# A change to a kernel

A Trainium2 kernel in raw Bass. Each change is traced through the code before it is run; then its result is given, and at the end why.

## The inputs

From the reference program:

~~~python
kernel_name = 'mk_macaron_d1_jaxref_r2_2e8390'
~~~

The reference program's inputs, by name, type and shape:

~~~text
L0_attn_x: float32 [8, 2048, 512]
L0_attn_x_proj_w: float32 [96, 512]
L0_attn_x_proj_b: float32 [96]
L0_attn_dt_proj_w: float32 [512, 64]
L0_attn_dt_proj_b: float32 [512]
L0_attn_A_log: float32 [512, 16]
L0_ffn_W_r: float32 [512, 512]
L0_ffn_W_k: float32 [512, 512]
L0_ffn_W_v: float32 [512, 512]
L0_ffn_mu_r: float32 [512]
L0_ffn_mu_k: float32 [512]
~~~

## The kernel

This version passes the check below.

~~~python
from contextlib import ExitStack
import concourse.bass as bass
from concourse import mybir
F32 = mybir.dt.float32
ALU = mybir.AluOpType
ACT = mybir.ActivationFunctionType
P = 128
T = 512
TT = T // P
D = 512
DG = D // P
N = 16
RANK = 64
PROJ = RANK + 2 * N
EPS = 1e-5
RING = 4
BG = 1
H_DEEP = 3
DBX_DEEP = 3
W_DEEP = 2
PER_BATCH = 4
WEIGHTS_LOADED = 16 * 11
AHEAD = 1
SUM_LATER = 6
WEIGH_LATER = 6
BEGUN_LATER = 4
STORE_AT = 6
LOAD_AT = 6
LN_LATER = 11
PHASES = 4 * N
def some(piece, lag, *ks):
    return [(piece, k, lag) for k in ks]
ORDER = (some("K1", 0, 0, 1, 2, 3)
         + some("R1", 0, 0, 1, 2)
         + some("V1", 0, 0)
         + some("R1", 0, 3)
         + some("T2", 2, 0, 1, 2)
         + some("V1", 0, 1, 2)
         + some("T2", 2, 3)
         + some("V1", 0, 3)
         + some("K2", 2, 0, 1, 2, 3)
         + some("R2", 2, 0)
         + some("Z", 0, 0, 1, 2, 3)
         + some("R2", 2, 1)
         + some("P", 0, 0)
         + some("R2", 2, 2)
         + some("C", 0, 0)
         + some("D", 0, 0, 1, 2, 3)
         + some("V2", 2, 0)
         + some("R2", 2, 3)
         + some("T1", -1, 0)
         + some("V2", 2, 1)
         + some("T1", -1, 1, 2, 3)
         + some("V2", 2, 2, 3))
PE_COST = {"T": 0.5, "Z": 0.7, "C": 0.3, "V": 0.7, "D": 0.8}
PE_STEPS = {"T": 1, "Z": 1, "K": DG, "R": DG, "V": DG, "P": DG, "C": 1, "D": 1}
ACT_STEPS = {"T": 2, "Z": 1, "K": 2, "R": 1, "V": 0, "P": 2, "C": 1, "D": 1}
LATER = dict(T=0, Z=1, K=1, R=1, V=0, P=1, C=0, D=1, mix=1)
SOFTPLUS_LATER = 1
STATS_SLOT = 10
KIND = {"1": 0, "2": 1, "Z": 2}
LAGS = range(-1, 4)
SPLIT = 16
def tiles_on_vector(m):
    return 2 if m < SPLIT else 1
def tile_of(unit):
    m, q = divmod(unit, TT)
    return (0, 2, 1, 3)[q] if m < SPLIT else q
def on_vector(unit):
    return tile_of(unit) < tiles_on_vector(unit // TT)
SUMS, WEIGHED = (sum(on_vector(u) == own for u in range(4 * N)) for own in (True, False))
def read_of(unit):
    return sum(on_vector(u) == on_vector(unit) for u in range(unit + 1))
def timetable():
    pe, act, dve = ([[] for _ in range(PHASES)] for _ in range(3))
    pool = [[] for _ in range(N)]
    begun_at, filled_at, read_at, normed_at = {}, {}, {}, {}
    steps = [(lag, p, k, s) for p, k, lag in ORDER for s in range(PE_STEPS[p[0]])]
    costs = [PE_COST.get(p[0], 1.0) for _, p, _, _ in steps]
    for r, (lag, p, k, s) in enumerate(steps):
        phase = int(PHASES * sum(costs[:r]) / sum(costs))
        pe[phase].append((lag, p, k, s))
        begun_at.setdefault((p, k), lag * PHASES + phase)
        filled_at[p, k] = lag * PHASES + phase
    in_turn = sorted(filled_at, key=lambda piece: filled_at[piece] % PHASES)
    def place(table, at, *what, most=3):
        while len(table[at % PHASES]) >= most:
            at += 1
        table[at % PHASES].append((at // PHASES,) + what)
        return at
    def give_pool(at, what, k):
        slot = at // 4 + DBX_DEEP - 1
        pool[slot % N].append((slot // N, what, k, 0))
        return 4 * (slot - DBX_DEEP + 2) - 1
    for p, k in in_turn:
        at = filled_at[p, k] + LATER[p[0]]
        for s in range(ACT_STEPS[p[0]]):
            at = place(act, at + (p[0] == "K" and s >= 1), p, k, s)
        read_at[p, k] = at
        if (p, k) == ("D", DG - 1):
            at += SOFTPLUS_LATER
            act[at % PHASES].insert(0, (at // PHASES, "L", 0, 0))
    for p, k in in_turn:
        if p[0] == "T":
            for s in range(2):
                read_at[p, k] = place(dve, read_at[p, k] + LATER["mix"] * (s == 0), p, k, s)
        if p[0] == "V":
            at = place(dve, max(filled_at[p, k], read_at["R" + p[1], k]) + LATER["V"], p, k, 0)
            read_at[p, k] = give_pool(at, "A" + p[1], k)
    for kind, at in (("2", 2 * PHASES + LN_LATER), ("Z", read_at["V1", TT - 1] + 1), ("1", -PHASES + 4 * STATS_SLOT)):
        for s in range(TT + 1):
            if kind == "Z" and s < TT:
                at = read_at["V1", s] + 1
            at = place(dve, at, "S" + kind, 0, s)
        at = give_pool(at, "N" + kind, 0) + 2
        for s in range(TT):
            at = place(act, at, "N" + kind, 0, s, most=2)
        normed_at[kind] = at
    check_order(begun_at, filled_at, read_at, normed_at)
    return pe, act, dve, pool
def check_order(begun_at, filled_at, read_at, normed_at):
    for piece in ("T1", "T2", "Z"):
        kind = piece[-1]
        assert begun_at[piece, 0] > normed_at[kind], (piece, begun_at[piece, 0], normed_at[kind])
    for before, after, wrap in (("T2", "Z", 2), ("Z", "1", 1), ("T1", "2", -2)):
        gap = normed_at[after] - TT - filled_at[before, DG - 1] + wrap * PHASES
        assert gap > 0, (before, after, gap)
    for which in "12":
        assert begun_at["K" + which, 0] > max(read_at["T" + which, g] for g in range(DG)), ("K", which)
        assert begun_at["V" + which, 0] > max(read_at["K" + which, g] for g in range(DG)), ("V", which)
    assert begun_at["P", 0] > max(read_at["Z", g] for g in range(DG))
    assert filled_at["C", 0] > read_at["P", 0]
    flat = [(p, k) for p, k, _ in ORDER]
    for new, old in zip(flat, flat[-RING:] + flat[:-RING]):
        begun = begun_at[new] % PHASES
        read = filled_at[old] % PHASES + read_at[old] - filled_at[old]
        assert begun + PHASES * (filled_at[old] % PHASES > begun) >= read - 1, (new, old)
class Step:
    def __init__(self, i, chunks):
        self.i, self.chunks = i, chunks
    def has(self, lag):
        return 0 <= self.i - lag < self.chunks
    def due(self, entries):
        return [(p, k, s, self.i - lag) for lag, p, k, s in entries if self.has(lag)]
def bank_table(chunks):
    table = {}
    for i in range(-1, chunks + 3):
        for piece, k, lag in ORDER:
            if 0 <= i - lag < chunks:
                table[i - lag, piece, k] = len(table)
    return table
def macaron_kernel(nc, x, ident, wr_t, wk_t, wv_t, mu_r, mu_k, xp_t, xp_b, dt_t, dt_b, a_log, scratch, out):
    chunks = x.shape[0]
    fills = bank_table(chunks)
    pe_share, act_share, dve_share, pool_share = timetable()
    assert chunks % PER_BATCH == 0 and chunks >= 8
    with ExitStack() as ctx:
        def sb(name, shape):
            return ctx.enter_context(nc.sbuf_tensor(name, shape, F32))
        def ps(name, shape):
            return ctx.enter_context(nc.psum_tensor(name, shape, F32))
        def sem(name):
            return ctx.enter_context(nc.semaphore(name))
        eye = sb("eye", [P, P])
        w_r = sb("w_r", [P, DG, D])
        w_k = sb("w_k", [P, DG, D])
        w_v = sb("w_v", [P, DG, D])
        w_x = sb("w_x", [P, DG, PROJ])
        w_dt = sb("w_dt", [RANK + 1, D])
        b_x = sb("b_x", [PROJ, 1])
        mu = sb("mu", [P, 2, DG])
        one_mu = sb("one_mu", [P, 2, DG])
        neg_a = sb("neg_a", [P, DG, N])
        zero = sb("zero", [P, 2, DG])
        eps = sb("eps", [P, TT])
        minus_half = sb("minus_half", [P, TT])
        minus_one = sb("minus_one", [P, TT])
        ones = sb("ones", [P, DG])
        xs = sb("xs", [P, RING, TT, D])
        xn = sb("xn", [P, TT, D])
        mixed = sb("mixed", [P, 2, DG, T + 1])
        carry = sb("carry", [P, 2, 2, DG])
        key = sb("key", [P, DG, T])
        gate = sb("gate", [P, TT, D])
        z_t = sb("z_t", [P, DG, T])
        dt_r = sb("dt_r", [RANK + 1, T])
        bc_t = sb("bc_t", [2 * N, T])
        bc_tok = sb("bc_tok", [P, 2, TT, 2 * N])
        dt = sb("dt", [P, 2, DG, T])
        u = sb("u", [P, DG, T])
        b_all = sb("b_all", [P, 2, BG, T])
        dbx = sb("dbx", [P, DBX_DEEP, DG, T])
        h = sb("h", [P, H_DEEP, DG, T])
        weighed = sb("weighed", [P, W_DEEP, TT - 1, D])
        state = sb("state", [P, N, DG])
        stats = sb("stats", [P, 3, TT, 6])
        mean_var = sb("mean_var", [P, 3, TT, 2])
        rstd = sb("rstd", [P, 3, TT])
        shift = sb("shift", [P, 3, TT])
        spare = sb("spare", [P, 1])
        ring = ps("ring", [P, RING, 512])
        dec = ps("dec", [P, 2, 512])
        h_tok = ps("h_tok", [P, 2, 512])
        weights_in = sem("weights_in")
        consts = sem("consts")
        a_exp = sem("a_exp")
        x_in = [sem(f"x_in{b}") for b in range(RING)]
        stored = sem("stored")
        scratch_in = sem("scratch_in")
        b_in = [sem(f"b_in{b}") for b in range(2)]
        filled = sem("filled")
        done = [sem(f"done{b}") for b in range(RING)]
        bn_done = [sem(f"bn_done{k}") for k in range(3)]
        stats_ready = [sem(f"stats_ready{k}") for k in range(3)]
        small = [sem(f"small{k}") for k in range(3)]
        normed = [sem(f"normed{k}") for k in range(3)]
        turned = sem("turned")
        carried = sem("carried")
        squared = sem("squared")
        x_added = sem("x_added")
        dt_ready = sem("dt_ready")
        u_ready = sem("u_ready")
        dbx_ready = sem("dbx_ready")
        saved = sem("saved")
        dec_ready = sem("dec_ready")
        scanned = sem("scanned")
        h_turned = sem("h_turned")
        summed = sem("summed")
        weighed_done = sem("weighed_done")
        landed = sem("landed")
        def after(value):
            return value if value > 0 else None
        def ffn_number(kind, j):
            if kind == 0:
                return j if j <= 2 else 2 * j - 2
            return min(2 * j + 3, chunks + j)
        def bank(j, piece, k):
            return fills[j, piece, k] % RING
        def bank_filled(it, j, piece, k):
            return filled, after(fills[j, piece, k] + 1)
        def read_through(it, j, piece, k):
            b = bank(j, piece, k)
            return done[b], after(fills[j, piece, k] // RING + 1)
        def transposed_before(it, phase):
            last = 0
            for i in (it.i - 1, it.i):
                for entries in pe_share[:phase if i == it.i else PHASES]:
                    for lag, piece, k, _ in entries:
                        if piece[0] in "TZ" and (i - lag, piece, k) in fills:
                            last = fills[i - lag, piece, k] + 1
            return last
        def program(eng, body):
            for i in range(-1, chunks + 3):
                body(Step(i, chunks))
        block = ctx.enter_context(nc.Block())
        @block.sync
        def _(sp):
            for dst, src in ((eye[:], ident), (mu[:, 0], mu_r), (mu[:, 1], mu_k), (b_x[:], xp_b),
                             (neg_a[:], a_log), (w_k[:], wk_t), (w_r[:], wr_t), (w_v[:], wv_t), (w_x[:], xp_t),
                             (w_dt[0:RANK, :], dt_t), (w_dt[RANK:RANK + 1, :], dt_b)):
                sp.dma_start(dst, src).then_inc(weights_in, 16)
            def load_b(j, group):
                half = group % 2
                rows = scratch[j % 2, BG * group:BG * (group + 1), :].unsqueeze(0).broadcast_to([P, BG, T])
                sp.dma_start(b_all[:, half], rows).then_inc(b_in[half], 16)
            def dram_chunk(tensor, j):
                return tensor[j].rearrange("(t p) d -> p t d", p=P)
            def body(it):
                for group in range(2, N // BG):
                    if group == STORE_AT and it.has(3):
                        j = it.i - 3
                        sp.wait_ge(x_added, TT * (ffn_number(1, j) + 1))
                        sp.dma_start(dram_chunk(out, j), xs[:, j % RING]).then_inc(stored, 16)
                    if group == LOAD_AT and it.has(-1):
                        j = it.i + 1
                        if it.has(3):
                            sp.wait_ge(stored, 16 * (it.i - 2))
                        sp.dma_start(xs[:, j % RING], dram_chunk(x, j)).then_inc(x_in[j % RING], 16)
                    if it.has(1):
                        sp.wait_ge(dbx_ready, after(N * (it.i - 1) + BG * (group - 1)))
                        load_b(it.i - 1, group)
                if it.has(0):
                    j = it.i
                    sp.wait_ge(*read_through(it, j, "P", 0))
                    sp.dma_start(scratch[j % 2, 0:N // 2], bc_t[0:N // 2, :]).then_inc(scratch_in, 16)
                    if (at := after(N * j - BG)) is not None:
                        sp.wait_ge(dbx_ready, at)
                    sp.dma_start(scratch[j % 2, N // 2:N], bc_t[N // 2:N, :]).then_inc(scratch_in, 16)
                    sp.wait_ge(scratch_in, after(32 * (j + 1)))
                    load_b(j, 0)
                    if (at := after(N * j)) is not None:
                        sp.wait_ge(dbx_ready, at)
                    load_b(j, 1)
            program(sp, body)
            sp.wait_ge(stored, 16 * chunks)
        @block.gpsimd
        def _(pool):
            pool.memset(zero[:], 0.0)
            pool.memset(eps[:], EPS)
            pool.memset(minus_half[:], -0.5)
            pool.memset(minus_one[:], -1.0)
            pool.memset(ones[:], 1.0)
            pool.memset(mixed[:, :, :, T:T + 1], 0.0)
            pool.wait_ge(weights_in, WEIGHTS_LOADED)
            pool.tensor_scalar(one_mu[:], mu[:], -1.0, 1.0, ALU.mult, ALU.add)
            pool.tensor_scalar(w_v[:], w_v[:], 0.25, None, ALU.mult).then_inc(consts, 1)
            pool.wait_ge(a_exp, 1)
            pool.tensor_scalar(neg_a[:], neg_a[:], -1.0, None, ALU.mult).then_inc(consts, 1)
            def scale_and_shift(it, j, kind):
                pool.wait_ge(stats_ready[kind], after(TT * (j + 1)))
                if (at := after(TT * j)) is not None:
                    pool.wait_ge(normed[kind], at)
                pool.tensor_tensor(rstd[:, kind], mean_var[:, kind, :, 1], eps[:], ALU.add).then_inc(
                    small[kind], 1)
                pool.tensor_tensor(shift[:, kind], mean_var[:, kind, :, 0], minus_one[:], ALU.mult).then_inc(
                    small[kind], 1)
                pool.wait_ge(small[kind], after(4 * j + 2))
                pool.tensor_tensor(rstd[:, kind], rstd[:, kind], minus_half[:], ALU.pow).then_inc(small[kind], 1)
                pool.wait_ge(small[kind], after(4 * j + 3))
                pool.tensor_tensor(shift[:, kind], shift[:, kind], rstd[:, kind], ALU.mult).then_inc(
                    small[kind], 1)
            def add(it, j, which, t):
                pool.wait_ge(*read_through(it, j, "V" + which, t))
                pool.tensor_tensor(xs[:, j % RING, t], xs[:, j % RING, t], gate[:, t], ALU.add).then_inc(
                    x_added, 1)
            def driving_terms(it, j):
                if (at := after(N * j)) is not None:
                    pool.wait_ge(dbx_ready, at)
                for g in range(DG):
                    if g == 0:
                        pool.wait_ge(dt_ready, j + 1)
                    pool.tensor_tensor(u[:, g], dt[:, j % 2, g], z_t[:, g], ALU.mult).then_inc(u_ready, 1)
            def save_state(j, n):
                pool.tensor_tensor(state[:, n, :], h[:, (N * j + n) % H_DEEP, :, T - 1], ones[:],
                                   ALU.mult).then_inc(saved, 1)
            def drive(it, j, n):
                if (at := after(DG * (N * j + n - DBX_DEEP + 1))) is not None:
                    pool.wait_ge(scanned, at)
                    save_state(*divmod(N * j + n - DBX_DEEP, N))
                if n == 0:
                    pool.wait_ge(u_ready, after(DG * (j + 1)))
                if n % BG == 0:
                    group = n // BG
                    pool.wait_ge(b_in[group % 2], after(16 * (N // BG // 2 * j + group // 2 + 1)))
                b_n = b_all[:, (n // BG) % 2, n % BG].unsqueeze(1).broadcast_to([P, DG, T])
                pool.tensor_tensor(dbx[:, (N * j + n) % DBX_DEEP], u[:], b_n, ALU.mult).then_inc(dbx_ready, 1)
            def accumulate(j, m):
                k, first = N * j + m, tiles_on_vector(m)
                pool.wait_ge(weighed_done, WEIGHED * j + read_of(TT * m + TT - 1))
                if m == SPLIT and m > 0:
                    pool.wait_ge(summed, SUMS * j + read_of(TT * m - 2))
                if k > 0:
                    pool.wait_ge(landed, 16 * k)
                pool.dma_start(xs[:, j % RING, first:TT], weighed[:, k % W_DEEP, first - 1:TT - 1],
                               accum_op=ALU.add).then_inc(landed, 16)
            def body(it):
                for slot in range(N):
                    if it.has(1):
                        drive(it, it.i - 1, slot)
                    for what, k, _, j in it.due(pool_share[slot]):
                        if what[0] == "A":
                            add(it, j, what[1], k)
                        if what[0] == "N":
                            scale_and_shift(it, j, KIND[what[1]])
                    j, m = divmod(N * (it.i - 1) + slot - BEGUN_LATER, N)
                    if 0 <= j < chunks:
                        accumulate(j, m)
                if it.has(0):
                    driving_terms(it, it.i)
            program(pool, body)
        @block.scalar
        def _(act):
            act.wait_ge(weights_in, WEIGHTS_LOADED)
            act.activation(neg_a[:], neg_a[:], ACT.Exp).then_inc(a_exp, 1)
            act.wait_ge(consts, 3)
            def decay(it, j, unit):
                n, g = unit // DG, unit % DG
                if n == 0:
                    act.wait_ge(dt_ready, j + 1)
                if (at := after(N * DG * j + unit - 1)) is not None:
                    act.wait_ge(scanned, at)
                act.activation(dec[:, unit % 2], dt[:, j % 2, g], ACT.Exp,
                               scale=neg_a[:, g, n:n + 1]).then_inc(dec_ready, 1)
            def first_x_prev(it, j, kind):
                q = ffn_number(kind, j)
                if kind == 0:
                    before = 1 if j > 2 else 0
                else:
                    before = 0 if j + 2 < chunks else 1
                if (at := after(DG * q)) is not None:
                    act.wait_ge(turned, at)
                act.copy(carry[:, before], mixed[:, :, :, T]).then_inc(carried, 1)
                act.wait_ge(carried, after(2 * q + 1))
                act.copy(mixed[:, :, :, 0], zero[:] if j % PER_BATCH == 0 else carry[:, kind]).then_inc(carried, 1)
                act.wait_ge(carried, after(2 * q + 2))
            def read_bank(it, j, piece, k, step):
                b = bank(j, piece, k)
                src, free, what = ring[:, b], done[b], piece[0]
                if step == 0:
                    if what == "Z" and k == 0:
                        if (at := after(DG * j)) is not None:
                            act.wait_ge(u_ready, at)
                    if what == "P":
                        if (at := after(32 * j)) is not None:
                            act.wait_ge(scratch_in, at)
                    if what == "C":
                        if (at := after(SUMS * (j - 1))) is not None:
                            act.wait_ge(summed, at)
                    act.wait_ge(*bank_filled(it, j, piece, k))
                    if what == "T" and k == 0:
                        first_x_prev(it, j, KIND[piece[1]])
                if what == "T":
                    ins = act.activation(mixed[:, step, k, 1:T + 1], src, ACT.Copy,
                                         scale=one_mu[:, step, k:k + 1])
                    if step == 1:
                        ins.then_inc(turned, 1)
                elif what == "K" and step == 0:
                    act.activation(key[:, k], src, ACT.Relu).then_inc(free, 1)
                elif what == "K":
                    act.wait_ge(*read_through(it, j, piece, k))
                    act.activation(key[:, k], key[:, k], ACT.Square).then_inc(squared, 1)
                elif what == "R":
                    if (at := after(TT * (ffn_number(KIND[piece[1]], j) - 1) + k + 1)) is not None:
                        act.wait_ge(x_added, at)
                    act.activation(gate[:, k], src, ACT.Tanh, scale=0.5).then_inc(free, 1)
                elif what == "Z":
                    act.copy(z_t[:, k], src).then_inc(free, 1)
                elif what == "P" and step == 0:
                    act.activation(dt_r[0:RANK, :], src[0:RANK], ACT.Identity, bias=b_x[0:RANK])
                elif what == "P":
                    act.activation(bc_t[:], src[RANK:PROJ], ACT.Identity, bias=b_x[RANK:PROJ]).then_inc(free, 1)
                elif what == "C":
                    act.copy(bc_tok[:, j % 2], src[:, 0:TT * 2 * N].rearrange("p (t c) -> p t c", t=TT)).then_inc(
                        free, 1)
                elif what == "D":
                    act.copy(dt[:, j % 2, k], src).then_inc(free, 1)
            def weigh(it, j, unit):
                m, t = unit // TT, tile_of(unit)
                k = N * j + m
                if read_of(unit) == 1:
                    act.wait_ge(*read_through(it, j, "C", 0))
                act.wait_ge(h_turned, N * TT * j + unit + 1)
                if k >= W_DEEP:
                    act.wait_ge(landed, 16 * (k - W_DEEP + 1))
                act.activation(weighed[:, k % W_DEEP, t - 1], h_tok[:, unit % 2], ACT.Copy,
                               scale=bc_tok[:, j % 2, t, N + m:N + m + 1]).then_inc(weighed_done, 1)
            def step_sizes(it, j):
                for g in range(DG):
                    act.wait_ge(*read_through(it, j, "D", g))
                act.activation(dt[:, j % 2], dt[:, j % 2], ACT.Softplus).then_inc(dt_ready, 1)
            def normalize(it, j, kind, t, phase):
                if t == 0:
                    act.wait_ge(small[kind], after(4 * (j + 1)))
                    if (at := after(transposed_before(it, phase))) is not None:
                        act.wait_ge(filled, at)
                act.activation(xn[:, t], xs[:, j % RING, t], ACT.Identity, scale=rstd[:, kind, t:t + 1],
                               bias=shift[:, kind, t:t + 1]).then_inc(normed[kind], 1)
            def body(it):
                for phase in range(PHASES):
                    if phase + AHEAD < PHASES and it.has(1):
                        decay(it, it.i - 1, phase + AHEAD)
                    if phase + AHEAD >= PHASES and it.has(0):
                        decay(it, it.i, phase + AHEAD - PHASES)
                    if not on_vector((phase - WEIGH_LATER) % PHASES):
                        if phase >= WEIGH_LATER and it.has(1):
                            weigh(it, it.i - 1, phase - WEIGH_LATER)
                        if phase < WEIGH_LATER and it.has(2):
                            weigh(it, it.i - 2, phase - WEIGH_LATER + PHASES)
                    for piece, k, step, j in it.due(act_share[phase]):
                        if piece == "L":
                            step_sizes(it, j)
                        elif piece[0] == "N":
                            normalize(it, j, KIND[piece[1]], step, phase)
                        else:
                            read_bank(it, j, piece, k, step)
            program(act, body)
        @block.vector
        def _(dve):
            dve.memset(dt_r[RANK:RANK + 1, :], 1.0).then_inc(consts, 1)
            dve.wait_ge(consts, 3)
            def scan(it, j, n, g):
                unit = n * DG + g
                if g == 0:
                    dve.wait_ge(dbx_ready, after(N * j + n + 1))
                    if (at := after(TT * (N * j + n - H_DEEP + 1))) is not None:
                        dve.wait_ge(h_turned, at)
                    if (at := after(N * j + n - H_DEEP + 1)) is not None:
                        dve.wait_ge(saved, at)
                dve.wait_ge(dec_ready, after(N * DG * j + unit + 1))
                dve.tensor_tensor_scan(h[:, (N * j + n) % H_DEEP, g], dec[:, unit % 2],
                                       dbx[:, (N * j + n) % DBX_DEEP, g],
                                       0.0 if j % PER_BATCH == 0 else state[:, n, g:g + 1],
                                       ALU.mult, ALU.add).then_inc(scanned, 1)
            def sum_column(it, j, unit):
                m, t = unit // TT, tile_of(unit)
                if unit == 0:
                    dve.wait_ge(*read_through(it, j, "C", 0))
                    dve.wait_ge(normed[2], after(TT * (j + 1)))
                dve.wait_ge(h_turned, N * TT * j + unit + 1)
                if m > 0:
                    dve.wait_ge(summed, SUMS * j + read_of(TT * (m - 1) + 2 * t))
                dve.scalar_tensor_tensor(
                    out=xs[:, j % RING, t], in0=h_tok[:, unit % 2], scalar=bc_tok[:, j % 2, t, N + m:N + m + 1],
                    in1=xs[:, j % RING, t], op0=ALU.mult, op1=ALU.add).then_inc(summed, 1)
            def statistics(it, j, kind, step):
                if step == 0 and kind == 0:
                    dve.wait_ge(x_in[j % RING], after(16 * (j // RING + 1)))
                if step == 0 and kind == 1:
                    dve.wait_ge(summed, SUMS * (j + 1))
                if step == tiles_on_vector(N - 1) and kind == 1:
                    dve.wait_ge(landed, 16 * N * (j + 1))
                if step < TT and kind == 2:
                    dve.wait_ge(x_added, after(TT * ffn_number(0, j) + step + 1))
                if step < TT:
                    if (at := after(TT * j)) is not None:
                        dve.wait_ge(stats_ready[kind], at)
                    dve.bn_stats(stats[:, kind, step], xs[:, j % RING, step]).then_inc(bn_done[kind], 1)
                else:
                    if (at := after(4 * j)) is not None:
                        dve.wait_ge(small[kind], at)
                    dve.wait_ge(bn_done[kind], after(TT * (j + 1)))
                    dve.memset(spare[:], 0.0)
                    for t in range(TT):
                        dve.bn_aggr(mean_var[:, kind, t], stats[:, kind, t]).then_inc(stats_ready[kind], 1)
            def mix(it, j, piece, k, step):
                kind, b = KIND[piece[1]], bank(j, piece, k)
                dve.wait_ge(turned, after(DG * ffn_number(kind, j) + k + 1))
                dst = mixed[:, step, k, 0:T]
                ins = dve.scalar_tensor_tensor(out=dst, in0=ring[:, b], scalar=mu[:, step, k:k + 1], in1=dst,
                                               op0=ALU.mult, op1=ALU.add)
                if step == 1:
                    ins.then_inc(done[b], 1)
            def gate_value(it, j, which, k):
                b = bank(j, "V" + which, k)
                dve.wait_ge(*bank_filled(it, j, "V" + which, k))
                dve.wait_ge(*read_through(it, j, "R" + which, k))
                dve.scalar_tensor_tensor(out=gate[:, k], in0=gate[:, k], scalar=1.0, in1=ring[:, b],
                                         op0=ALU.add, op1=ALU.mult).then_inc(done[b], 1)
            def body(it):
                for phase in range(PHASES):
                    n, unit = phase // 4, phase % 4
                    if it.has(1):
                        scan(it, it.i - 1, n, unit)
                    if on_vector((phase - SUM_LATER) % PHASES):
                        if phase >= SUM_LATER and it.has(1):
                            sum_column(it, it.i - 1, phase - SUM_LATER)
                        if phase < SUM_LATER and it.has(2):
                            sum_column(it, it.i - 2, phase - SUM_LATER + PHASES)
                    for piece, k, step, j in it.due(dve_share[phase]):
                        if piece[0] == "S":
                            statistics(it, j, KIND[piece[1]], step)
                        if piece[0] == "T":
                            mix(it, j, piece, k, step)
                        if piece[0] == "V":
                            gate_value(it, j, piece[1], k)
            program(dve, body)
        @block.tensor
        def _(pe):
            pe.wait_ge(weights_in, WEIGHTS_LOADED)
            pe.wait_ge(consts, 3)
            def turn_h(it, j, unit):
                m, t = unit // TT, tile_of(unit)
                if t == 0:
                    pe.wait_ge(scanned, DG * (N * j + m + 1))
                before, old = (j, unit - 2) if unit >= 2 else (j - 1, unit - 2 + PHASES)
                if before >= 0 and on_vector(old):
                    pe.wait_ge(summed, SUMS * before + read_of(old))
                if before >= 0 and not on_vector(old):
                    pe.wait_ge(weighed_done, WEIGHED * before + read_of(old))
                for g in range(DG):
                    ins = pe.transpose(h_tok[:, unit % 2, g * P:(g + 1) * P],
                                       h[:, (N * j + m) % H_DEEP, g, t * P:(t + 1) * P], eye[:])
                ins.then_inc(h_turned, 1)
            def operands(piece, k, step):
                c = step
                cols = slice(k * P, (k + 1) * P)
                if piece[0] == "K":
                    return w_k[:, c, cols], mixed[:, 1, c, 0:T]
                if piece[0] == "R":
                    return mixed[:, 0, c, cols], w_r[:, c]
                if piece[0] == "V":
                    return key[:, c, cols], w_v[:, c]
                return w_x[:, c], z_t[:, c]
            def fill_bank(it, j, piece, k, step):
                f, b = fills[j, piece, k], bank(j, piece, k)
                what, dst = piece[0], ring[:, bank(j, piece, k)]
                cols = slice(k * P, (k + 1) * P)
                if step == 0:
                    if (at := after(f // RING)) is not None:
                        pe.wait_ge(done[b], at)
                    if what in "TZ":
                        pe.wait_ge(normed[KIND[piece[-1]]], after(TT * (j + 1)))
                    if what == "K" and k == 0:
                        pe.wait_ge(*read_through(it, j, "T" + piece[1], DG - 1))
                    if what == "V" and k == 0:
                        pe.wait_ge(squared, after(DG * (ffn_number(KIND[piece[1]], j) + 1)))
                    if what == "P":
                        pe.wait_ge(*read_through(it, j, "Z", DG - 1))
                    if what == "C":
                        pe.wait_ge(*read_through(it, j, "P", 0))
                if what in "TZ":
                    for t in range(TT):
                        ins = pe.transpose(dst[:, t * P:(t + 1) * P], xn[:, t, cols], eye[:])
                elif what == "C":
                    for t in range(TT):
                        ins = pe.matmul(dst[:, t * 2 * N:(t + 1) * 2 * N], bc_t[:, t * P:(t + 1) * P],
                                        eye[0:2 * N, 0:2 * N], start=True, stop=True)
                elif what == "D":
                    ins = pe.matmul(dst, w_dt[:, cols], dt_r[:], start=True, stop=True)
                else:
                    stationary, moving = operands(piece, k, step)
                    ins = pe.matmul(dst[0:PROJ] if what == "P" else dst, stationary, moving,
                                    start=(step == 0), stop=(step == PE_STEPS[what] - 1))
                if step == PE_STEPS[what] - 1:
                    ins.then_inc(filled, 1)
            def body(it):
                for phase in range(PHASES):
                    if phase >= SUM_LATER and it.has(1):
                        turn_h(it, it.i - 1, phase - SUM_LATER)
                    if phase < SUM_LATER and it.has(2):
                        turn_h(it, it.i - 2, phase - SUM_LATER + PHASES)
                    for piece, k, step, j in it.due(pe_share[phase]):
                        fill_bank(it, j, piece, k, step)
            program(pe, body)
def kernel(L0_attn_x, L0_attn_x_proj_w, L0_attn_x_proj_b, L0_attn_dt_proj_w, L0_attn_dt_proj_b, L0_attn_A_log,
           L0_ffn_W_r, L0_ffn_W_k, L0_ffn_W_v, L0_ffn_mu_r, L0_ffn_mu_k):
    import concourse.bacc as bacc
    import numpy as np
    from concourse.bass_utils import run_bass_kernel_spmd
    def rows(w):
        w = np.asarray(w)
        return np.ascontiguousarray(w.reshape(-1, P, w.shape[1]).transpose(1, 0, 2))
    x = np.asarray(L0_attn_x)
    batch, length, _ = x.shape
    assert length == 4 * T
    arrays = {
        "x": np.ascontiguousarray(x.reshape(batch * length // T, T, D)),
        "ident": np.eye(P, dtype=np.float32),
        "wr_t": rows(np.asarray(L0_ffn_W_r).T),
        "wk_t": rows(np.asarray(L0_ffn_W_k).T),
        "wv_t": rows(np.asarray(L0_ffn_W_v).T),
        "mu_r": np.ascontiguousarray(np.asarray(L0_ffn_mu_r).reshape(DG, P).T),
        "mu_k": np.ascontiguousarray(np.asarray(L0_ffn_mu_k).reshape(DG, P).T),
        "xp_t": rows(np.asarray(L0_attn_x_proj_w).T),
        "xp_b": np.ascontiguousarray(np.asarray(L0_attn_x_proj_b).reshape(PROJ, 1)),
        "dt_t": np.ascontiguousarray(np.asarray(L0_attn_dt_proj_w).T),
        "dt_b": np.ascontiguousarray(np.asarray(L0_attn_dt_proj_b).reshape(1, D)),
        "a_log": rows(np.asarray(L0_attn_A_log)),
    }
    nc = bacc.Bacc("TRN2", target_bir_lowering=False, num_devices=1)
    args = {name: nc.dram_tensor(f"in_{name}", a.shape, mybir.dt.from_np(a.dtype), kind="ExternalInput").ap()
            for name, a in arrays.items()}
    scratch = nc.dram_tensor("scratch_b", (2, N, T), F32, kind="Internal").ap()
    out = nc.dram_tensor("out_y", arrays["x"].shape, F32, kind="ExternalOutput").ap()
    macaron_kernel(nc, **args, scratch=scratch, out=out)
    got = run_bass_kernel_spmd(nc, [{f"in_{name}": a for name, a in arrays.items()}], core_ids=[0])
    return got.results[0]["out_y"].reshape(batch, length, D)
~~~

## The check

Each version is built for the chip and then run in the instruction-level simulator with its race detector on. The run must end, and the outputs must be finite and agree with the reference within bounds. A version can fail by a data race, a semaphore race, a deadlock, NaN or inf, wrong values, a read of memory that it has not written, or a refusal by the build. The simulator fills memory that was never written with NaN and refuses most reads of bytes that still belong to an earlier tile.

## Change 1, to the kernel above

~~~diff
--- before.py
+++ after.py
@@ -19,7 +19,8 @@
 DBX_DEEP = 3
 W_DEEP = 2
 PER_BATCH = 4
-WEIGHTS_LOADED = 16 * 11
+FIRST_LOADED = 16 * 3
+WEIGHTS_LOADED = 16 * 6
 AHEAD = 1
 SUM_LATER = 6
 WEIGH_LATER = 6
@@ -201,7 +202,11 @@
         ring = ps("ring", [P, RING, 512])
         dec = ps("dec", [P, 2, 512])
         h_tok = ps("h_tok", [P, 2, 512])
+        first_in = sem("first_in")
+        w_k_in = sem("w_k_in")
+        w_r_in = sem("w_r_in")
         weights_in = sem("weights_in")
+        one_mu_ready = sem("one_mu_ready")
         consts = sem("consts")
         a_exp = sem("a_exp")
         x_in = [sem(f"x_in{b}") for b in range(RING)]
@@ -255,27 +260,33 @@
         block = ctx.enter_context(nc.Block())
         @block.sync
         def _(sp):
-            for dst, src in ((eye[:], ident), (mu[:, 0], mu_r), (mu[:, 1], mu_k), (b_x[:], xp_b),
-                             (neg_a[:], a_log), (w_k[:], wk_t), (w_r[:], wr_t), (w_v[:], wv_t), (w_x[:], xp_t),
+            def dram_chunk(tensor, j):
+                return tensor[j].rearrange("(t p) d -> p t d", p=P)
+            def load_x(j):
+                sp.dma_start(xs[:, j % RING], dram_chunk(x, j)).then_inc(x_in[j % RING], 16)
+            load_x(0)
+            for dst, src in ((eye[:], ident), (mu[:, 0], mu_r), (mu[:, 1], mu_k)):
+                sp.dma_start(dst, src).then_inc(first_in, 16)
+            sp.dma_start(w_k[:], wk_t).then_inc(w_k_in, 16)
+            sp.dma_start(w_r[:], wr_t).then_inc(w_r_in, 16)
+            for dst, src in ((w_v[:], wv_t), (b_x[:], xp_b), (neg_a[:], a_log), (w_x[:], xp_t),
                              (w_dt[0:RANK, :], dt_t), (w_dt[RANK:RANK + 1, :], dt_b)):
                 sp.dma_start(dst, src).then_inc(weights_in, 16)
             def load_b(j, group):
                 half = group % 2
                 rows = scratch[j % 2, BG * group:BG * (group + 1), :].unsqueeze(0).broadcast_to([P, BG, T])
                 sp.dma_start(b_all[:, half], rows).then_inc(b_in[half], 16)
-            def dram_chunk(tensor, j):
-                return tensor[j].rearrange("(t p) d -> p t d", p=P)
             def body(it):
                 for group in range(2, N // BG):
                     if group == STORE_AT and it.has(3):
                         j = it.i - 3
                         sp.wait_ge(x_added, TT * (ffn_number(1, j) + 1))
                         sp.dma_start(dram_chunk(out, j), xs[:, j % RING]).then_inc(stored, 16)
-                    if group == LOAD_AT and it.has(-1):
+                    if group == LOAD_AT and it.has(-1) and it.i >= 0:
                         j = it.i + 1
                         if it.has(3):
                             sp.wait_ge(stored, 16 * (it.i - 2))
-                        sp.dma_start(xs[:, j % RING], dram_chunk(x, j)).then_inc(x_in[j % RING], 16)
+                        load_x(j)
                     if it.has(1):
                         sp.wait_ge(dbx_ready, after(N * (it.i - 1) + BG * (group - 1)))
                         load_b(it.i - 1, group)
@@ -301,11 +312,13 @@
             pool.memset(minus_one[:], -1.0)
             pool.memset(ones[:], 1.0)
             pool.memset(mixed[:, :, :, T:T + 1], 0.0)
-            pool.wait_ge(weights_in, WEIGHTS_LOADED)
-            pool.tensor_scalar(one_mu[:], mu[:], -1.0, 1.0, ALU.mult, ALU.add)
-            pool.tensor_scalar(w_v[:], w_v[:], 0.25, None, ALU.mult).then_inc(consts, 1)
-            pool.wait_ge(a_exp, 1)
-            pool.tensor_scalar(neg_a[:], neg_a[:], -1.0, None, ALU.mult).then_inc(consts, 1)
+            pool.wait_ge(first_in, FIRST_LOADED)
+            pool.tensor_scalar(one_mu[:], mu[:], -1.0, 1.0, ALU.mult, ALU.add).then_inc(one_mu_ready, 1)
+            def prepare_weights():
+                pool.wait_ge(weights_in, WEIGHTS_LOADED)
+                pool.tensor_scalar(w_v[:], w_v[:], 0.25, None, ALU.mult).then_inc(consts, 1)
+                pool.wait_ge(a_exp, 1)
+                pool.tensor_scalar(neg_a[:], neg_a[:], -1.0, None, ALU.mult).then_inc(consts, 1)
             def scale_and_shift(it, j, kind):
                 pool.wait_ge(stats_ready[kind], after(TT * (j + 1)))
                 if (at := after(TT * j)) is not None:
@@ -365,14 +378,18 @@
                     j, m = divmod(N * (it.i - 1) + slot - BEGUN_LATER, N)
                     if 0 <= j < chunks:
                         accumulate(j, m)
+                if it.i == -1:
+                    prepare_weights()
                 if it.has(0):
                     driving_terms(it, it.i)
             program(pool, body)
         @block.scalar
         def _(act):
-            act.wait_ge(weights_in, WEIGHTS_LOADED)
-            act.activation(neg_a[:], neg_a[:], ACT.Exp).then_inc(a_exp, 1)
-            act.wait_ge(consts, 3)
+            act.wait_ge(one_mu_ready, 1)
+            def prepare_decays():
+                act.wait_ge(weights_in, WEIGHTS_LOADED)
+                act.activation(neg_a[:], neg_a[:], ACT.Exp).then_inc(a_exp, 1)
+                act.wait_ge(consts, 3)
             def decay(it, j, unit):
                 n, g = unit // DG, unit % DG
                 if n == 0:
@@ -473,11 +490,13 @@
                             normalize(it, j, KIND[piece[1]], step, phase)
                         else:
                             read_bank(it, j, piece, k, step)
+                if it.i == -1:
+                    prepare_decays()
             program(act, body)
         @block.vector
         def _(dve):
             dve.memset(dt_r[RANK:RANK + 1, :], 1.0).then_inc(consts, 1)
-            dve.wait_ge(consts, 3)
+            dve.wait_ge(first_in, FIRST_LOADED)
             def scan(it, j, n, g):
                 unit = n * DG + g
                 if g == 0:
@@ -556,8 +575,7 @@
             program(dve, body)
         @block.tensor
         def _(pe):
-            pe.wait_ge(weights_in, WEIGHTS_LOADED)
-            pe.wait_ge(consts, 3)
+            pe.wait_ge(first_in, FIRST_LOADED)
             def turn_h(it, j, unit):
                 m, t = unit // TT, tile_of(unit)
                 if t == 0:
@@ -586,6 +604,13 @@
                 what, dst = piece[0], ring[:, bank(j, piece, k)]
                 cols = slice(k * P, (k + 1) * P)
                 if step == 0:
+                    if (j, k) == (0, 0) and what == "K":
+                        pe.wait_ge(w_k_in, 16)
+                    if (j, k) == (0, 0) and what == "R":
+                        pe.wait_ge(w_r_in, 16)
+                    if (j, k) == (0, 0) and what == "V":
+                        pe.wait_ge(weights_in, WEIGHTS_LOADED)
+                        pe.wait_ge(consts, 3)
                     if (at := after(f // RING)) is not None:
                         pe.wait_ge(done[b], at)
                     if what in "TZ":
~~~

### Trace

**Step 1. Hunks in order.**
- Constants: `FIRST_LOADED = 48`, `WEIGHTS_LOADED = 96`.
- Semaphores: `first_in`, `w_k_in`, `w_r_in` and `one_mu_ready` are new.
- Sync: chunk 0 of `x` loads first into `xs[:, 0]` (`x_in[0]`). Then come `eye` and both halves of `mu` on `first_in`, `w_k` and `w_r` on their own semaphores, and six loads on `weights_in`. The loop load is limited to `it.i >= 0`.
- Pool: waits `first_in`, writes `one_mu`, increments `one_mu_ready`. The scaling of `w_v` and `neg_a` moves into `prepare_weights`, at the end of trip -1.
- Scalar: waits `one_mu_ready`. The Exp of `neg_a` and the wait for `consts` 3 move to the end of trip -1.
- Vector: `consts` 3 becomes `first_in` 48.
- Tensor: starts on `first_in`; waits are added before the first K, R and V.

**Step 2. Load counts.** `first_in` has three loads, 3*16 = 48. `weights_in` has `w_v`, `b_x`, `neg_a`, `w_x` and two parts of `w_dt`, so 6*16 = 96. `w_k_in` and `w_r_in` have one load each and are waited at 16. Every wait asks for the full total, so a partial completion cannot meet it, which is the rule the Trainium skill gives in its DMA page. The counts agree.

**Step 3. Is chunk 0 loaded once?** `load_x(0)` precedes the loop. Trip -1 would have loaded j = 0 and is now excluded. Trip 0 loads j = 1, trip 3 loads j = 4 after `stored` 16, and trip chunks-2 loads the last chunk. `x_in[0]` reaches 16 for j = 0 and 32 for j = 4, as `16 * (j // RING + 1)` asks. Each chunk has one load.

**Step 4. Tensor and the weights.** Trip -1 has only T1 of chunk 0, which reads `xn` and `eye`; `eye` is covered by `first_in`. Trip 0 begins with K1 k=0 and waits `w_k_in`, then R1 k=0 waits `w_r_in`. V1 k=0 waits `weights_in` 96 and `consts` 3. In `ORDER`, the lag 0 pieces Z, P, C and D follow V1 k=0, so `w_x`, `w_dt`, scaled `w_v` and the ones row of `dt_r` are covered. K2, R2 and V2 of chunk 0 come in trip 2. No weight is read early.

**Step 5. Scalar in trip -1.** It reads `one_mu`, `zero` and column T of `mixed`. `one_mu_ready` follows the pool memsets in pool order, so its completion increment covers them. `b_x` is read by P in trip 0, after `prepare_decays`. `decay` needs `it.has(0)` or `it.has(1)`, both false at i = -1, so `neg_a` is first used as a scale after `consts` 3. These reads are covered.

**Step 6. Can the deferred preparation deadlock?** Pool in trip -1 has only `scale_and_shift(0, kind 0)`; `drive` is off, and `accumulate` computes a negative j. It waits `stats_ready[0]` 4, which vector reaches after `x_in[0]`. Scalar then normalizes, tensor transposes, and scalar and vector read the banks. At the end scalar waits `weights_in`, issues Exp and raises `a_exp`. Pool has scaled `w_v`, waits `a_exp` and scales `neg_a`. `consts` gets one from vector and two from pool, so 3. Tensor first waits for it in trip 0. No cycle appears.

**Step 7. What did vector's removed wait order?** Directly, vector reads `mu`, covered by `first_in`, while `spare`, `stats` and `mean_var` are its own. `mixed[..., 0:T]` comes through `turned`, raised by scalar after `one_mu_ready`. Vector's own operands are therefore safe. The transitive effect on pool needs its own step.

**Step 8. Pool's constants in `scale_and_shift(0, 0)`.** The writes are `pool.memset(eps[:], EPS)` and `pool.memset(minus_one[:], -1.0)`, neither with an increment. The first reads are `tensor_tensor(rstd, mean_var, eps[:], ALU.add)` and `tensor_tensor(shift, mean_var, minus_one[:], ALU.mult)`.
Before the change, vector waited `consts` 3. Two of those increments were completions of pool instructions issued after the memsets. Vector then produced `stats_ready[0]`, and pool waited on it. The chain was memset, `consts`, vector, `stats_ready`, pool read.
After the change vector waits `first_in` (DMA), `x_in[0]` (DMA) and its own `bn_done[0]`. None descends from a pool instruction. Pool waits `first_in` and `stats_ready[0]`; `one_mu_ready` is waited only by scalar, and vector's path to `stats_ready[0]` does not pass through scalar.
Could an earlier mix on vector bring scalar's knowledge in? T1 of chunk 0 needs `normed[0]` 4, which needs `small[0]` 4 from this same `scale_and_shift`, so no mix can precede it. `at = after(0)` drops the `normed` wait as well. No semaphore path joins the memsets to these two reads.

**Step 9. Does issue order on pool close it?** The Trainium skill's GPSIMD page says that consecutive Pool instructions are no barrier between cores, though each core takes its own 16 partitions in order; the danger it names is a read across cores, and these reads are on the same partitions. On silicon the values are therefore probably right, also given the time the x load takes. The check, however, is a race detector over accesses. The program guards comparable pool dependences with the pool's own semaphore: `small[kind]` 4j+2 before `pow` on `rstd`, 4j+3 before the product, and `u_ready` before `drive` reads `u`, all lanewise on the same partitions. That treats pool issue order as no order. Under the same rule, `eps` and `minus_one` are unordered write-read pairs.

**Step 10. Remaining constants.** `minus_half` is read after `small[0]` 2, a completion of later pool instructions, so it is ordered. `ones` is read in `save_state`, after `scanned`, long after scalar and tensor waited on `consts`. `zero` was covered in step 5. Pool's in-place scaling of `w_v` follows `weights_in`, and that of `neg_a` follows `a_exp`. Only `eps` and `minus_one` lost their order.

**Step 11. Weighing.** Loads, counts, weights and progress all hold, and values should be correct if the run is allowed to finish. The one fault is the lost chain from the pool memsets through `consts` and vector back to pool, met at the first `scale_and_shift` in trip -1. It is present on every schedule as a missing edge. The forecast is a data race on `eps`, then `minus_one`. The remaining doubt is whether the detector accepts in-order execution on pool for memsets several instructions back.

Verdict before the run: it fails with a data race (chance of passing: 30 in 100).

### Result

The version failed with a data race.

~~~text
RaceCondition: Single-core race (core 0)
READ(eps) without proper synchronization with prior op WRITE(eps) which is Pool instruction #6, but this READ is only synchronized with Pool instructions through #4.
Prior Instruction I-1341 :  PL Memset out=[dt.float32@eps_set:[[4, 128], [1, 4]]] mode=Const constant=925353388 
Current Instruction I-1349 :  PL TensorTensor wait:S[stats_ready0]>=4 out=[dt.float32@rstd_set:[[12, 128], [1, 4]]] in=[dt.float32@mean_var_set+1:[[24, 128], [2, 4]], dt.float32@eps_set:[[4, 128], [1, 4]]] op=AluOpType.add  update:S[small0]++1
~~~

## Trying a fix

Step 8 found this fault: Pool write #6, the `eps` memset, is beyond the #4 that the read waiting `stats_ready0` >= 4 is synchronized with. Pool must wait on its own later completion; `one_mu_ready` follows all memsets, so one wait also mends `minus_one`.

~~~diff
--- before.py
+++ after.py
@@ -315,4 +315,5 @@
             pool.wait_ge(first_in, FIRST_LOADED)
             pool.tensor_scalar(one_mu[:], mu[:], -1.0, 1.0, ALU.mult, ALU.add).then_inc(one_mu_ready, 1)
+            pool.wait_ge(one_mu_ready, 1)
             def prepare_weights():
                 pool.wait_ge(weights_in, WEIGHTS_LOADED)
~~~

The completion of `one_mu` follows the memsets, as the `consts` increments did before the change, so the new wait orders `eps`, `minus_one`, `minus_half` and `ones` before their reads. It needs only `first_in`, so it adds no cycle, and the count of 1 is its single increment. The remaining risk is a second lost edge hidden behind this race; the moved weight waits appear complete. Chance of passing: 88 in 100.

The patched version passed the check.

The patch cures the fault: `pool.wait_ge(one_mu_ready, 1)` gives Pool a real completion to wait for, and no second lost edge showed, though the patched version was not run on a chip. The run does not show that the `minus_one` read would have failed alone. Pool only gives up running on past `one_mu`. An increment on the `minus_one` memset, awaited in `scale_and_shift`, is another place. The try says that a Pool wait on its own later completion is enough; a start-up wait of vector on `one_mu_ready` would also do, since `stats_ready[0]` would carry the order back to Pool as before the change.

## Why change 1 failed

The rule, as the message bears it out: a Pool read needs a semaphore path from the Pool write or from a later Pool compute instruction, or an explicit drain of Pool between the two, and issue order alone does not count. In the passing kernel `dve.wait_ge(consts, 3)` needed both Pool increments of `consts`, from instructions issued after the memsets, and vector's `stats_ready[0]` carried that order back to Pool.

On a chip harm is unclear. The Trainium skill's GPSIMD page warns of a read of partitions that a different core wrote in the preceding Pool instruction. `eps` and `rstd` both start at partition 0, over 128 partitions, so each core reads what it wrote itself, and the x load and the statistics lie between. No chip run is shown.

The trace in hindsight. Step 8 decided it: it found that no path to `stats_ready[0]` descends from a Pool instruction after the memsets, and named `eps` first. The counts of step 2 hold on recount: 3*16 = 48 and 6*16 = 96; so does the `consts` total of step 6, 1 + 2 = 3.

Step 9 inferred the checker's rule from the kernel's own Pool waits, a guess. The message settles that doubt for `eps`: Pool issue order gives no order, even with memsets several instructions back. The `minus_one` pair is likely the same fault, since its memset comes later than that of `eps`; the message does not name it, and the patched version's wait covers both.

To carry over. When a wait on one engine is removed or replaced, check whether it also carried the completion of another engine's unsignalled writes to later reads of them, that engine's own reads included.
